# A change to a kernel

A Trainium2 kernel in raw Bass for eight cores. Each change is traced through the code before it is run; then its result is given, and at the end why.

## The inputs

From the reference program:

~~~python
kernel_name = 'mk_sandwich_d1_jaxref_2048_fb4429'
def setup_inputs(seed: int = 0):
    np.random.seed(seed)
    _w = jnp.asarray
    def _L0_attn_setup():
        import jax, jax.numpy as jnp
        import numpy as np
        DIM = 2048
        HEADS = 32
        WINDOW = 8
        B = 4
        N = 197
        def _local_mask(w, n):
            i = jnp.arange(n)[:, None]
            j = jnp.arange(n)[None, :]
            d = jnp.abs(i - j).astype(jnp.float32)
            in_win = (j >= i - w) & (j < i + w)
            return jnp.where(in_win, (w - d / 2.0) / w, 0.0)
        key = jax.random.key(seed)
        k1, k2, k3, k4 = jax.random.split(key, 4)
        x = jax.random.normal(k1, (B, N, DIM), dtype=jnp.float32)
        qkv_w = jax.random.normal(k2, (3 * DIM, DIM), dtype=jnp.float32) * 0.02
        proj_w = jax.random.normal(k3, (DIM, DIM), dtype=jnp.float32) * 0.02
        proj_b = jax.random.normal(k4, (DIM,), dtype=jnp.float32) * 0.02
        return {'x': x, 'qkv_w': qkv_w, 'proj_w': proj_w, 'proj_b': proj_b}
    _L0_attn_in = _L0_attn_setup()
    def _L0_ffn_setup():
        import jax, jax.numpy as jnp
        import numpy as np
        D_IN = 2048
        D_OUT = 2048
        EPS = 1e-05
        key = jax.random.key(seed)
        k_x, k_w = jax.random.split(key)
        x = jax.random.normal(k_x, (8, 2048, D_IN), dtype=jnp.float32)
        weight = jax.random.normal(k_w, (D_OUT, D_IN), dtype=jnp.float32)
        gamma = jnp.ones((D_OUT,), dtype=jnp.float32)
        beta = jnp.zeros((D_OUT,), dtype=jnp.float32)
        ln_weight = jnp.ones((D_IN,), dtype=jnp.float32)
        ln_bias = jnp.zeros((D_IN,), dtype=jnp.float32)
        return {'x': x, 'weight': weight, 'gamma': gamma, 'beta': beta, 'ln_weight': ln_weight, 'ln_bias': ln_bias}
    _L0_ffn_in = _L0_ffn_setup()
    _d = {
        "L0_attn_x": _L0_attn_in["x"],
        "L0_attn_qkv_w": _L0_attn_in["qkv_w"],
        "L0_attn_proj_w": _L0_attn_in["proj_w"],
        "L0_attn_proj_b": _L0_attn_in["proj_b"],
        "L0_ffn_weight": _L0_ffn_in["weight"],
        "L0_ffn_gamma": _L0_ffn_in["gamma"],
        "L0_ffn_beta": _L0_ffn_in["beta"],
        "L0_ffn_ln_weight": _L0_ffn_in["ln_weight"],
        "L0_ffn_ln_bias": _L0_ffn_in["ln_bias"],
    }
    _x0 = _d["L0_attn_x"]
    _d["L0_attn_x"] = jax.random.normal(jax.random.fold_in(jax.random.key(seed), 1), (1, 8192, 2048), dtype=_x0.dtype)
    del _x0
    return _d
~~~

## The kernel

This version passes the check below. Parts that the changes do not touch are left out, as marked.

~~~python
import numpy as np
import ml_dtypes
import concourse.bass as bass
import concourse.mybir as mybir
from concourse.bass_utils import run_bass_kernel_spmd
F32 = mybir.dt.float32
BF16 = mybir.dt.bfloat16
FP8 = mybir.dt.float8e4
U8 = mybir.dt.uint8
AF = mybir.ActivationFunctionType
ALU = mybir.AluOpType
AX = mybir.AxisListType
D = 2048
HD = 64
NCORES = 8
OWN = 1024
HALO = 8
NT = 8
TOK = OWN + 2 * HALO
KWIN = 144
KG = 347
SW = NT * KWIN
PSTEP = 5 * 128
NEG = -1.0e30
EPS = 1e-5
SEQ = 8192
NB = 512
HALFW = 8 * NB
FULLW = 16 * NB
VROW = 8 * 128
V_ITEMS = ([(0, vt) for vt in range(8)] + [(0, 8)] + [(1, vt) for vt in range(8)]
           + [(2, vt) for vt in range(8)] + [(2, 8)] + [(3, vt) for vt in range(8)])
STEPS = 64
LAG_S = 3
LAG_T = LAG_S + 3
QUERIES = 2 * KWIN
LEAD = 1
FFN0 = 1 + NT - LEAD
SLOTS = FFN0 + NT
NBANK = 6
HS = 1024
ATT_STRIPS = 27
class Count:
    def __init__(self, nc, name):
        self.sem = nc.alloc_semaphore(name)
        self.n = 0
    def on(self, inst):
        self.n += 1
        inst.then_inc(self.sem, 1)
        return self.n
def build_program():
    nc = bass.Bass("TRN2", target_bir_lowering=False)
    x_hbm = nc.dram_tensor("x_shard", [OWN + 2 * HALO, D], F32, kind="ExternalInput").ap()
    qk_strips = nc.dram_tensor("qk_strips", [32, 128, 16, 128], F32, kind="ExternalInput").ap()
    v_w = nc.dram_tensor("v_w", [4, 128, FULLW], F32, kind="ExternalInput").ap()
    proj_wt = nc.dram_tensor("proj_wt", [4, 128, FULLW], F32, kind="ExternalInput").ap()
    ffn_wt = nc.dram_tensor("ffn_wt", [D, D], F32, kind="ExternalInput").ap()
    bias_bc = nc.dram_tensor("bias_bc", [3, 128, D], F32, kind="ExternalInput").ap()
    lnwb_bc = nc.dram_tensor("lnwb_bc", [2, 128, D], BF16, kind="ExternalInput").ap()
    masks = nc.dram_tensor("masks", [2, 128, SW], BF16, kind="ExternalInput").ap()
    ident_in = nc.dram_tensor("ident", [128, 128], BF16, kind="ExternalInput").ap()
    y_hbm = nc.dram_tensor("y_scratch", [OWN, D], F32, kind="Internal").ap()
    sc_scr = nc.dram_tensor("sc_scr", [1], F32, kind="Internal").ap()
    out_hbm = nc.dram_tensor("out", [OWN, D], F32, kind="ExternalOutput").ap()
    def sem(name):
        return nc.alloc_semaphore(name)
# ... lines 67 to 69 left out
    at_lnp = at_attn + 32 * OWN
    at_wp = at_lnp + 8192
    at_lnT = at_wp + 32768
    at_v = at_lnT + 32 * TOK
    at_f = at_v + 16 * VROW * 2
    size_f = 69760
    nc.alloc_sbuf_tensor("arena", [128, at_f + size_f - nc.sbuf_base], U8)
    def place(name, cols, dtype, at, rows=128):
        return nc.alloc_sbuf_tensor_at(name, [rows, cols], dtype, offset=at)
    ident = place("identb", 128, BF16, at_small)
    rolled = place("rolledb", 128, BF16, at_small + 256)
# ... lines 81 to 93 left out
    fin = place("fin", 16, F32, at_small + 2528)
    Wp = place("Wp", 4 * FULLW, BF16, at_wp)
    xbuf = place("xbuf", 3 * D, F32, at_wp)
    xbuf3 = place("xbuf3", D, F32, at_f)
    xbuf4 = place("xbuf4", D, F32, at_f + 40960)
    xhalo = place("xhalo", D, F32, at_f + 51840)
    lnbf = place("lnbf", 2 * D, BF16, at_wp + 24576)
    lnT = place("lnT", 16 * TOK, BF16, at_lnT)
    VTOK = place("VTOK", 16 * VROW, BF16, at_v)
    Wf = place("Wf", 16 * VROW * 2, FP8, at_v)
    fwstage = place("fwstage", 2 * HS, F32, at_f)
    wbf = place("wbf", 4 * D, BF16, at_f + 8192)
    Vt = place("Vt", 16 * 4 * 128, BF16, at_f + 24576)
    KTz = place("KTz", 4 * TOK, BF16, at_f + 40960)
    pstrip = place("pstrip", 2 * PSTEP, BF16, at_f + 49280)
    vhal = place("vhal", NB, F32, at_f + 60032, rows=64)
    QT = place("QT", 2 * OWN, BF16, at_f + 51840)
    tstrip = place("tstrip", 12 * KWIN, F32, at_f + 55936)
    ptbuf = place("ptbuf", 8 * 128, BF16, at_f + 62848)
    ptail = place("ptail", 2 * 64, BF16, at_f + 64896)
    maskm = place("maskm", SW, BF16, at_f + 65152)
    maskb = place("maskb", SW, BF16, at_f + 67456)
    lnw = place("lnw", D, BF16, at_f + 8192)
    lnb = place("lnb", D, BF16, at_f + 12288)
    ymid = place("ymid", D, F32, at_f + 49152)
    junk = place("junk", D, BF16, at_wp + 57344)
    xre = place("xre", D, F32, at_f + 16384)
    abuf = place("abuf", 3 * D, F32, at_f + 24576)
    xnb = place("xnb", 2 * D, BF16, at_f + 57344)
    gam = place("gam", D, F32, at_wp)
    bet = place("bet", D, F32, at_wp + 8192)
    fbuf = place("fbuf", 3 * D, F32, at_wp + 16384)
    ybuf = place("ybuf", 2 * D, F32, at_wp + 40960)
    attnT3 = attnT[:].rearrange("p (k c) -> p k c", c=OWN)
    lnT3 = lnT[:].rearrange("p (k c) -> p k c", c=TOK)
    VTOK4 = VTOK[:].rearrange("p (h t c) -> p h t c", t=8, c=128)
    Vt4 = Vt[:].rearrange("p (h s c) -> p h s c", s=4, c=128)
    banks = [nc.alloc_psum_tensor(f"bank{i}", [128, NB], F32) for i in range(8)]
    vbanks = banks[0:4]
    tpx = [banks[4][:].bitcast(BF16), banks[5][:].bitcast(BF16)]
    qkbanks = banks[0:3]
    sbanks = banks[3:5]
    tbank = banks[5][:].bitcast(BF16)
    obank = banks[6]
    mbanks = [banks[7], banks[2], banks[0], banks[1], banks[3], banks[4]]
    tpe = [banks[5][:].bitcast(BF16), banks[6][:].bitcast(BF16)]
# ... lines 140 to 155 left out
    vt_clear = sem("v_ends_cleared")
    vt_made = sem("v_ends_made")
    def xs(u):
        slot = (u - 1) % 5
        if u == 0:
            return xhalo[:]
        return xbuf[:, slot * D:(slot + 1) * D] if slot < 3 else (xbuf3 if slot == 3 else xbuf4)[:]
    def ls(u):
        return lnbf[:, u % 2 * D:(u % 2 + 1) * D]
    def mvc(u, i, n=1):
        return mv[:, 4 * u + i:4 * u + i + n]
    def x_evac(u, half):
        src = tpx[half].rearrange("p (k c) -> p k c", c=128)
        parts = [(0, 0, 8), (64, 8 + OWN, 8)] if u == 0 else [(0, 8 + 128 * (u - 1), 128)]
        return [(lnT3[:, half * 8:(half + 1) * 8, do:do + wd], src[:, :, so:so + wd]) for so, do, wd in parts]
    def v_evac(n):
        ng, vt = V_ITEMS[n]
        return (VTOK4[:, 4 * ng:4 * ng + 4, vt, :], vbanks[n % 4][:].rearrange("p (h c) -> p h c", c=128))
    def v_end(ng, b, h2):
        p0 = 32 * (2 * (b % 2) + h2)
        return Vt4[p0:p0 + 16, 4 * ng:4 * ng + 4, b // 2, 64 * h2:64 * h2 + 64]
    def v_by_dve(n):
        return V_ITEMS[n][1] == 8 or n % 2 == 0
    def v_evacuated(n):
        count = len([i for i in range(n + 1) if v_by_dve(i) == v_by_dve(n)])
        return (v_evv if v_by_dve(n) else v_evs), count
    groups = [(0, 8, 512), (1, 0, KG), (1, KG, KG), (0, 520, 512), (1, 2 * KG, TOK - 2 * KG)]
    q_through = [1, 1, 1, 2, 2]
# ... lines 184 to 192 left out
    biased = sem("biased")
# ... lines 194 to 205 left out
    def step(g):
        return 0 <= g < STEPS
    def wslot(n):
        return wbf[:, (n % 4) * D:(n % 4 + 1) * D]
    def qt(ph):
        return QT[:, (ph % 2) * OWN:(ph % 2 + 1) * OWN]
    def ktz(ph):
        return KTz[:, (ph % 2) * 2 * TOK:(ph % 2 + 1) * 2 * TOK].rearrange("p (h c) -> p h c", c=TOK)
    def ts(g):
        return tstrip[:, (g % 3) * 4 * KWIN:(g % 3 + 1) * 4 * KWIN]
    def ts3(g):
        return ts(g).rearrange("p (u c) -> p u c", c=KWIN)
    def pu(g):
        return pstrip[:, (g % 2) * PSTEP:(g % 2) * PSTEP + 512].rearrange("p (u c) -> p u c", c=128)
    def p_ends(g):
        return pstrip[:, (g % 2) * PSTEP + 512:(g % 2 + 1) * PSTEP]
    def pt(g):
        return ptbuf[:, (g % 2) * 512:(g % 2 + 1) * 512]
    def pt_end(g, i):
        return ptail[64 * i:64 * i + 64, (g % 2) * 64 + 32 * i:(g % 2) * 64 + 32 * i + 32].rearrange(
            "p (h c) -> p h c", c=16)
    def window(mask_, g, i):
        b = 2 * (g % 4) + i
        return mask_[:, b * KWIN:(b + 1) * KWIN][:, None, :].broadcast_to([128, 2, KWIN])
    def neg_max(g):
        return soft[:, (g % 4) * 12:(g % 4) * 12 + 4]
    def total(g):
        return soft[:, (g % 4) * 12 + 4:(g % 4) * 12 + 8]
    def rtotal(g):
        return soft[:, (g % 4) * 12 + 8:(g % 4) * 12 + 12]
    def done_groups(G, half):
        return [n for n in range(5 * STEPS // 4) if step(G) and (16 * n + 15) // 10 == 2 * G + half]
    def o_out(g, h2):
        ph, i = divmod(g, 4)
        return (attnT[h2 * 64:h2 * 64 + 64, ph * OWN + 256 * i:ph * OWN + 256 * i + 256]
                .rearrange("p (b c) -> p b c", c=128),
                obank[h2 * 64:h2 * 64 + 64, :].rearrange("p (b h c) -> p b h c", h=2, c=128)[:, :, h2, :])
    def fw_strip(i):
        return ffn_wt[(i // 2) * 128:(i // 2 + 1) * 128, (i % 2) * HS:(i % 2 + 1) * HS]
    def fw_slot(i):
        return fwstage[:, (i % 2) * HS:(i % 2 + 1) * HS]
    def fw_sign(i):
        return Wf[:, (i // 2) * 2 * VROW + (i % 2) * HS:(i // 2) * 2 * VROW + (i % 2 + 1) * HS]
    def att_strip(G):
        kc, odd = divmod(G - 11, 4)
        i = 2 * kc + odd // 2
        return i if kc >= 0 and odd % 2 == 0 and i < ATT_STRIPS else None
    lead = [("p", t_, ng) for t_, ng in ((0, 0), (0, 1), (1, 0), (1, 1), (0, 2), (0, 3))]
    rest = [("p", t_, ng) for t_ in range(LEAD, NT) for ng in range(4) if ("p", t_, ng) not in lead]
    ffn = [("f", t_, ng) for t_ in range(NT) for ng in range(4)]
    order = lead + rest + ffn
    gidx = {g: i for i, g in enumerate(order)}
    early = [(i, kc) for i in range(4) for kc in range(14)]
    wp_in = [sem(f"p_w_in{ng}") for ng in range(4)]
    projb_in = sem("projb_in")
    lnp_in = [sem("lnw_in"), sem("lnb_in")]
    gb_in = [sem("gam_in"), sem("bet_in")]
    bank_mm = sem("t_bank_mm")
    evacd = sem("t_evacd")
    xre_in = sem("t_xre_in")
    a_sq = sem("t_a_sq")
    a_var = sem("t_a_var")
    a_rstd = sem("t_a_rstd")
    y_var = sem("t_y_var")
    y_rstd = sem("t_y_rstd")
    f_var = sem("t_f_var")
    f_rstd = sem("t_f_rstd")
    y_made = sem("t_y_made")
    y_out = sem("t_y_out")
    y_sq = sem("t_y_sq")
    xn_made = sem("t_xn_made")
    half_tr = sem("t_half_transposed")
    tev_v = sem("t_tr_evac_v")
    tev_s = sem("t_tr_evac_s")
# ... lines 280 to 295 left out
    s_own = Count(nc, "s_own")
    def sc(t_, i, n=1):
        return tst[:, t_ * 16 + i:t_ * 16 + i + n]
    def at(t_):
        return abuf[:, (t_ % 3) * D:(t_ % 3 + 1) * D]
    def xb(t_):
        return xnb[:, (t_ % 2) * D:(t_ % 2 + 1) * D]
    def ft(t_):
        return fbuf[:, (t_ % 3) * D:(t_ % 3 + 1) * D]
    def yt(t_):
        return ybuf[:, (t_ % 2) * D:(t_ % 2 + 1) * D]
    def bank(i):
        return mbanks[i % NBANK][:]
    def halfT(t_, half):
        return (attnT3[:, half * 8:(half + 1) * 8, 128 * t_:128 * t_ + 128],
                tpe[half].rearrange("p (k c) -> p k c", c=128))
    def block(ap, ng):
        return ap[:, ng * NB:(ng + 1) * NB]
    def tail_strips(s):
        return range(ATT_STRIPS + 3 * (s - 1), min(32, ATT_STRIPS + 3 * s)) if s >= 1 else range(0)
    def job(j):
        return 0 <= j < NT
    def turned(s):
        j = s - 2 if s < FFN0 else s - 3
        return j if job(j) and s != FFN0 else None
    with nc.Block() as blk:
        @blk.sync
        def _(q):
            q.dma_start(out=ident[:], in_=ident_in).then_inc(ident_in_sem, 16)
            q.wait_ge(halo_zero, 1)
            q.dma_start(out=xhalo[0:8, :], in_=x_hbm[0:8, :]).then_inc(x_in[0], 16)
            q.dma_start(out=xhalo[64:72, :], in_=x_hbm[OWN + HALO:OWN + 2 * HALO, :]).then_inc(x_in[0], 16)
            q.wait_ge(applied, 9)
            q.dma_start(out=maskm[:], in_=masks[0]).then_inc(mask_in[0], 16)
            q.dma_start(out=maskb[:], in_=masks[1]).then_inc(mask_in[1], 16)
            q.dma_start(out=projb[:], in_=bias_bc[0]).then_inc(projb_in, 16)
            for i in range(32):
                if i >= 2:
                    q.wait_ge(signed, i - 1)
                    q.wait_ge(amaxed, i - 1)
                q.dma_start(out=fw_slot(i), in_=fw_strip(i)).then_inc(fw_in[i % 2], 16)
            q.wait_ge(all_max, 1)
            q.dma_start(out=sc_scr[None, :], in_=srow[:]).then_inc(max_out, 16)
            q.wait_ge(max_out, 16)
            q.dma_start(out=scalev[:], in_=sc_scr[None, :].to_broadcast((128, 1))).then_inc(max_in, 16)
            q.wait_ge(bank_mm, gidx[("p", NT - 1, 3)] + 1)
            q.dma_start(out=gam[:], in_=bias_bc[1]).then_inc(gb_in[0], 16)
            q.dma_start(out=bet[:], in_=bias_bc[2]).then_inc(gb_in[1], 16)
            for t_ in range(NT):
                q.wait_ge(y_out, 16 * (t_ + 1))
                if t_ >= 2:
                    q.wait_ge(out_made, t_ - 1)
                q.dma_start(out=yt(t_), in_=y_hbm[128 * t_:128 * t_ + 128, :]).then_inc(y_in[t_ % 2], 16)
            for ng in range(4):
                q.wait_ge(out_made, NT + ng)
                q.dma_start(out=block(out_hbm[OWN - 128:OWN, :], ng), in_=block(ft(NT - 1), ng)).then_inc(last_out, 16)
            q.wait_ge(last_out, 64)
        @blk.gpsimd
        def _(g_):
            def load_x(u):
                if u >= 6:
                    g_.wait_ge(applied, u - 4)
                g_.dma_start(out=xs(u), in_=x_hbm[HALO + 128 * (u - 1):HALO + 128 * u, :]).then_inc(x_in[u], 16)
            def load_v(i, ng, c0, c1):
                g_.dma_start(out=vwbf[:, (ng % 2) * FULLW + c0:(ng % 2) * FULLW + c1],
                             in_=v_w[ng][:, c0:c1]).then_inc(vw_in[i], 16)
            def load_strip(n):
                if n >= 4:
                    g_.wait_ge(group_mm, 5 * (n // 2 - 1))
                g_.dma_start(out=wslot(n), in_=qk_strips[n // 2 + 16 * (n % 2)].rearrange("p k c -> p (k c)")
                             ).then_inc(qk_in[n % 4], 16)
            def load_proj(ng):
                g_.dma_start(out=Wp[:, ng * FULLW:(ng + 1) * FULLW], in_=proj_wt[ng]).then_inc(wp_in[ng], 16)
            def bias(g, i):
                g_.wait_ge(masked, 2 * g + i + 1)
                g_.tensor_add(ts3(g)[:, 2 * i:2 * i + 2, :], ts3(g)[:, 2 * i:2 * i + 2, :],
                              window(maskb, g, i)).then_inc(biased, 1)
# ... lines 373 to 380 left out
            for n in range(len(V_ITEMS)):
                if n == 9:
                    g_.wait_ge(tile_mm, 9)
                    load_v(3, 2, 0, FULLW)
                    load_strip(0)
                    load_strip(1)
                if n == 17:
                    g_.wait_ge(tile_mm, 17)
                    load_v(4, 3, 0, FULLW)
                    load_strip(2)
                    load_strip(3)
                    load_proj(0)
                    load_proj(1)
                ng, vt = V_ITEMS[n]
                if 1 <= vt < 8:
                    g_.wait_ge(*v_evacuated(n))
                    for h2 in range(2):
                        g_.tensor_copy(v_end(ng, vt - 1, h2), VTOK4[0:16, 4 * ng:4 * ng + 4, vt, 64 * h2:64 * h2 + 64]
                                       ).then_inc(vt_made, 1)
            g_.wait_ge(mask_in[1], 16)
            for G in range(STEPS + LAG_T):
                g, r_ = G - LAG_S, G - LAG_S - 2
                if step(G) and G % 4 in (1, 2) and 1 <= G // 4 < 15:
                    load_strip(2 * (G // 4 + 1) + G % 4 - 1)
                if G == STEPS:
                    g_.wait_ge(group_mm, 5 * STEPS // 4)
                    load_proj(2)
                    load_proj(3)
                    g_.dma_start(out=xre[:], in_=x_hbm[HALO:HALO + 128, :]).then_inc(xre_in, 16)
                    g_.dma_start(out=lnw[:], in_=lnwb_bc[0]).then_inc(lnp_in[0], 16)
                    g_.dma_start(out=lnb[:], in_=lnwb_bc[1]).then_inc(lnp_in[1], 16)
                if step(r_):
                    g_.wait_ge(recip, r_ + 1)
                    if r_ >= 2:
                        g_.wait_ge(p_tr, r_ - 1)
                    g_.tensor_mul(p_ends(r_).rearrange("p (u c) -> p u c", c=32)[:, :, 0:16], ts3(r_)[:, :, 128:KWIN],
                                  rtotal(r_)[:, :, None].broadcast_to([128, 4, 16]))
                    g_.tensor_mul(pu(r_), ts3(r_)[:, :, 0:128],
                                  rtotal(r_)[:, :, None].broadcast_to([128, 4, 128])).then_inc(normed, 1)
                if step(g):
                    bias(g, 0)
                    bias(g, 1)
            for s_ in range(1, SLOTS + 1):
# ... lines 424 to 426 left out
                j = s_ - 1
                if job(j):
                    g_.wait_ge(y_made, j + 1)
                    if j:
                        g_.wait_ge(y_out, 16 * j)
                    g_.dma_start(out=y_hbm[128 * j:128 * j + 128, :], in_=at(j)).then_inc(y_out, 16)
                    if j + 1 < NT:
                        g_.dma_start(out=xre[:], in_=x_hbm[HALO + 128 * (j + 1):HALO + 128 * (j + 2), :]
                                     ).then_inc(xre_in, 16)
                u = s_ - FFN0 - 1
                if 0 <= u < NT - 1:
                    g_.wait_ge(out_made, u + 1)
# ... lines 439 to 442 left out
        def _(t):
            def x_transposes(u):
                t.wait_ge(applied, u + 1)
                for half in range(2):
                    if u:
                        t.wait_ge(tx_v if half == 0 else tx_s, u)
                    for k8 in range(8):
                        kc = half * 8 + k8
                        last = t.transpose(tpx[half][:, k8 * 128:(k8 + 1) * 128],
                                           ls(u)[:, kc * 128:(kc + 1) * 128], ident[:])
                    last.then_inc(half_tx, 1)
            def v_bank_free(n):
                if n >= 4:
                    t.wait_ge(*v_evacuated(n - 4))
            def v_tile(n, k0, k1):
                ng, vt = V_ITEMS[n]
                if k0 == 0:
                    if vt == 0:
                        t.wait_ge(vw_in[0 if ng == 0 else ng + 1], 16)
                    t.wait_ge(tx_v, min(vt + 1, 8) + 1)
                    t.wait_ge(tx_s, min(vt + 1, 8) + 1)
                    v_bank_free(n)
                elif n == 0:
                    t.wait_ge(vw_in[1], 16)
                for kc in range(k0, k1):
                    last = t.matmul(vbanks[n % 4][:], lnT[:, kc * TOK + 128 * vt:kc * TOK + 128 * vt + 128],
                                    vwbf[:, (ng % 2) * FULLW + kc * NB:(ng % 2) * FULLW + (kc + 1) * NB],
                                    start=(kc == 0), stop=(kc == 15))
                if k1 == 16:
                    last.then_inc(tile_mm, 1)
# ... lines 473 to 486 left out
            def qk(n0, n1):
                for n in range(n0, n1):
# ... lines 489 to 491 left out
                    if kc == 0:
                        if gi < 2:
                            t.wait_ge(qk_in[(2 * ph + gi) % 4], 16 * ((2 * ph + gi) // 4 + 1))
                        if gg < 3:
                            t.wait_ge(*v_evacuated([32, 33, 30][gg]))
                        else:
                            p0, g0 = divmod(gg - 3, 5)
                            if groups[g0][0]:
                                t.wait_ge(k_evv, 3 * p0 + k_through[g0])
                                t.wait_ge(k_evs, 3 * p0 + k_through[g0])
                            else:
                                t.wait_ge(q_ev, 2 * p0 + q_through[g0])
                    last = t.matmul(qkbanks[gg % 3][:, 0:wd],
# ... lines 505 to 509 left out
            def scores(g, i):
                ph, b = g // 4, 2 * (g % 4) + i
                t.wait_ge(q_ev, 2 * ph + b // 4 + 1)
                t.wait_ge(k_evv, 3 * ph + (128 * b + KWIN - 1) // KG + 1)
                t.wait_ge(k_evs, 3 * ph + (128 * b + KWIN - 1) // KG + 1)
                if 2 * g + i >= 2:
                    t.wait_ge(masked, 2 * g + i - 1)
                elif i == 0:
                    t.wait_ge(*v_evacuated(31))
                t.matmul(sbanks[i][:, 0:QUERIES], qt(ph)[:, 128 * b:128 * b + 128],
                         ktz(ph)[:, :, 128 * b:128 * b + KWIN], start=True, stop=True).then_inc(score_mm, 1)
            def transposes(g):
                t.wait_ge(normed, g + 1)
                if g:
                    t.wait_ge(p_ev, g)
                for u in range(4):
                    t.transpose(tbank[:, u * 128:u * 128 + 128], pu(g)[:, u, :], ident[:])
                last = t.transpose(tbank[:, 512:640], p_ends(g), rolled[:])
                last.then_inc(p_tr, 1)
            def values(g):
                ph = g // 4
                t.wait_ge(p_ev, g + 1)
                if g:
                    t.wait_ge(o_evv, g)
                    t.wait_ge(o_evs, g)
                for i in range(2):
                    t.matmul(obank[:, i * 256:i * 256 + 256], VTOK4[:, ph, 2 * (g % 4) + i, :],
                             pt(g)[:, i * 256:i * 256 + 256], start=(i == 0), stop=False)
                last = t.matmul(obank[:].rearrange("p (u c) -> p u c", c=128)[:, :, 112:128], Vt4[:, ph, g % 4, :],
                                ptail[:, (g % 2) * 64:(g % 2) * 64 + 64], start=False, stop=True)
                last.then_inc(o_mm, 1)
            def tail_mm(i, k0, k1):
                stage, t_, ng = order[i]
                for kc in range(k0, k1):
                    if i < 4 and kc in (0, 14, 15):
                        t.wait_ge(o_evv, 4 * max(kc + 1, 14))
                        t.wait_ge(o_evs, 4 * max(kc + 1, 14))
                    if kc == 0:
                        if stage == "p" and t_ < 2:
                            t.wait_ge(wp_in[ng], 16)
                        if i >= NBANK:
                            t.wait_ge(evacd, i - NBANK + 1)
                        elif i == 1 or i == 3:
                            t.wait_ge(k_evv, 45 + k_through[i + 1])
                            t.wait_ge(k_evs, 45 + k_through[i + 1])
                        elif i == 2:
                            t.wait_ge(q_ev, 32)
                        elif i >= 4:
                            t.wait_ge(masked, 2 * STEPS + i - 5)
                    rhs = (Wp[:, (ng * 16 + kc) * NB:(ng * 16 + kc + 1) * NB] if stage == "p"
                           else Wf[:, kc * 2 * VROW + ng * NB:kc * 2 * VROW + (ng + 1) * NB])
                    last = t.matmul(bank(i), attnT[:, kc * OWN + 128 * t_:kc * OWN + 128 * t_ + 128], rhs,
                                    start=(kc == 0), stop=(kc == 15))
                if k1 == 16:
                    last.then_inc(bank_mm, 1)
            t.wait_ge(ident_in_sem, 16)
            x_transposes(0)
            x_transposes(1)
            for n in range(len(V_ITEMS)):
                if V_ITEMS[n][1] == 8:
                    v_halos(n)
                    continue
                v_tile(n, 0, 8)
                if n + 2 <= 8:
                    x_transposes(n + 2)
                v_tile(n, 8, 16)
            t.wait_ge(padded, 4)
            t.wait_ge(vt_made, 56)
            for G in range(STEPS + LAG_T):
                g, h = G - LAG_S, G - LAG_T
                def between(part):
                    if step(G):
                        qk(20 * G + 5 * part, 20 * G + 5 * part + 5)
                    else:
                        p = 4 * (G - STEPS) + part
                        for i, kc in early[p * 56 // (4 * LAG_T):(p + 1) * 56 // (4 * LAG_T)]:
                            tail_mm(i, kc, kc + 1)
                if step(h):
                    transposes(h)
                between(0)
                if step(g):
                    scores(g, 0)
                between(1)
                between(2)
                if step(g):
                    scores(g, 1)
                between(3)
                if step(h):
                    values(h)
            for i in range(4):
                tail_mm(i, 14, 16)
            for i in range(4, len(lead)):
                tail_mm(i, 0, 16)
            for s_ in range(1, SLOTS):
                stage, t_ = ("p", s_ - 1 + LEAD) if s_ < FFN0 else ("f", s_ - FFN0)
                if s_ == FFN0:
                    t.wait_ge(signed, 32)
                if stage == "f":
                    t.wait_ge(tev_v, t_ + 1)
                    t.wait_ge(tev_s, t_ + 1)
                for ng in range(4):
                    if gidx[(stage, t_, ng)] >= len(lead):
                        tail_mm(gidx[(stage, t_, ng)], 0, 16)
                    j = turned(s_)
                    if ng == (2 if s_ < FFN0 else 0) and j is not None:
                        t.wait_ge(xn_made, j + 1)
                        for half in range(2):
                            if j:
                                t.wait_ge(tev_v if half == 0 else tev_s, j)
                            for k8 in range(8):
                                kc = half * 8 + k8
                                last = t.transpose(tpe[half][:, k8 * 128:(k8 + 1) * 128],
                                                   xb(j)[:, kc * 128:(kc + 1) * 128], ident[:])
                            last.then_inc(half_tr, 1)
        @blk.scalar
        def _(s):
            def x_copy(u):
                s.wait_ge(half_tx, 2 * u + 2)
                for dst, src in x_evac(u, 1):
                    last = s.copy(dst, src)
                last.then_inc(tx_s, 1)
            def v_copy(n):
                s.wait_ge(tile_mm, n + 1)
                if V_ITEMS[n][1] == 8:
                    if n > 8:
                        s.wait_ge(*v_evacuated(8))
                    for i in range(2):
                        s.copy(vhal[32 * i:32 * i + 2 * HALO, :],
                               vbanks[n % 4][64 + 32 * i:64 + 32 * i + 2 * HALO, :]).then_inc(v_half, 1)
                    return
                dst, src = v_evac(n)
                s.copy(dst, src).then_inc(v_evs, 1)
            def k_copy(gg):
                ph, gi = divmod(gg, 5)
                is_k, c0, wd = groups[gi]
                if is_k:
                    s.wait_ge(group_mm, gg + 1)
                    if ph >= 2:
                        s.wait_ge(score_mm, 8 * (ph - 1))
                    s.copy(ktz(ph)[64:128, 1, c0:c0 + wd], qkbanks[gg % 3][64:128, 0:wd]).then_inc(k_evs, 1)
            def sign(i):
                if i < ATT_STRIPS:
                    s.wait_ge(o_mm, 4 * (i // 2 + 1))
                s.wait_ge(fw_in[i % 2], 16 * (i // 2 + 1))
                s.activation(fw_sign(i), fw_slot(i), AF.Sign, saturate=False).then_inc(signed, 1)
            def rstd(dst, src, n, ready, eps, scale=1.0):
                s.wait_ge(ready, n)
                s.wait_ge(s_own.sem, s_own.on(s.activation(dst, src, AF.Ln, bias=eps[:], scale=scale)))
                return s.activation(dst, dst, AF.Exp, scale=-0.5)
# ... lines 659 to 669 left out
            for G in range(STEPS + LAG_T + 1):
                m, h, o = G - LAG_S - 1, G - LAG_T, G - LAG_T - 1
                if step(h):
# ... lines 673 to 675 left out
                    s.copy(pt(h), tbank[:, 0:512])
                    for i in range(2):
                        last = s.copy(pt_end(h, i), tbank[64 * i:64 * i + 64, 512:528][:, None, :].broadcast_to([64, 2, 16]))
                    last.then_inc(p_ev, 1)
                if step(o):
                    s.wait_ge(o_mm, o + 1)
                    dst, src = o_out(o, 1)
                    s.copy(dst, src).then_inc(o_evs, 1)
                for gg in done_groups(G - 1, 1):
                    k_copy(gg)
                if step(m):
                    s.wait_ge(maxed, m + 1)
                    for u in range(4):
                        last = s.activation(ts3(m)[:, u, :], ts3(m)[:, u, :], AF.Exp, bias=neg_max(m)[:, u:u + 1],
                                            accum_out=total(m)[:, u:u + 1])
                    last.then_inc(exped, 1)
                for gg in done_groups(G, 0):
                    k_copy(gg)
                if att_strip(G) is not None:
                    sign(att_strip(G))
            def squares(s_, j):
                return xb(j) if s_ < FFN0 else junk[:]
            for s_ in range(1, SLOTS + 1):
                todo = list(tail_strips(s_))
                j, u = s_ - 1, s_ - FFN0 - 1
                if job(j):
                    s.wait_ge(evacd, gidx[("p", j, 3)] + 1)
                    if s_ < FFN0 and j >= 2:
                        s.wait_ge(half_tr, 2 * (j - 2) + 2)
                    elif s_ == FFN0:
                        s.wait_ge(bank_mm, 4 * NT)
                    elif s_ > FFN0:
                        s.wait_ge(y_sq, j)
                    s.activation(squares(s_, j), at(j), AF.Square, accum_out=sc(j, 4)).then_inc(a_sq, 1)
                for i in todo:
                    sign(i)
                if 0 <= u < NT - 1:
                    s.wait_ge(f_made, u + 1)
                    if job(j):
                        s.wait_ge(a_sq, j + 1)
                    elif j == NT:
                        s.wait_ge(y_sq, NT)
                    else:
                        s.wait_ge(f_sq, u)
                    s.activation(junk[:], ft(u), AF.Square, accum_out=sc(u, 14)).then_inc(f_sq, 1)
                if job(j):
                    rstd(sc(j, 7), sc(j, 6), j + 1, a_var, epsv).then_inc(a_rstd, 1)
                if 0 <= u < NT - 1:
                    rstd(sc(u, 14), sc(u, 14), u + 1, f_var, epsv).then_inc(f_rstd, 1)
                    s.wait_ge(f_bias, u + 1)
                    s.activation(ft(u), ft(u), AF.Identity, bias=sc(u, 15), scale=sc(u, 14)).then_inc(f_normed, 1)
                if u == NT - 2:
                    s.wait_ge(f_sq, NT - 1)
                    for ng in range(4):
                        s.wait_ge(last_made, ng + 1)
                        s.activation(block(junk, ng), block(ft(NT - 1), ng), AF.Square,
                                     accum_out=fin[:, 4 + ng:5 + ng]).then_inc(last_sq, 1)
                if u == NT - 1:
                    rstd(fin[:, 11:12], fin[:, 10:11], NT, f_var, epsv).then_inc(f_rstd, 1)
                    s.wait_ge(f_bias, NT)
                    s.wait_ge(y_in[u % 2], 16 * (u // 2 + 1))
                    for ng in range(4):
                        s.activation(block(yt(u), ng), block(yt(u), ng), AF.Identity,
                                     bias=fin[:, 12:13]).then_inc(last_y, 1)
                if turned(s_) is not None:
                    s.wait_ge(half_tr, 2 * turned(s_) + 2)
                    dst, src = halfT(turned(s_), 1)
                    s.copy(dst, src).then_inc(tev_s, 1)
                if job(j):
                    s.wait_ge(y_made, j + 1)
                    s.wait_ge(a_sq, j + 1)
                    if job(u):
                        s.wait_ge(f_sq, u + 1)
                    s.activation(squares(s_, j), at(j), AF.Square, accum_out=sc(j, 10)).then_inc(y_sq, 1)
                    rstd(sc(j, 12), sc(j, 12), j + 1, y_var, eps2, 1.0 + EPS).then_inc(y_rstd, 1)
        @blk.vector
        def _(v):
            def then(inst):
                v.wait_ge(v_own.sem, v_own.on(inst))
            def x_stats(u):
                v.wait_ge(x_in[u], 32 if u == 0 else 16)
                for c in range(4):
                    done = v_own.on(v.bn_stats(bnst[:, 24 * u + 6 * c:24 * u + 6 * c + 6],
                                               xs(u)[:, c * NB:(c + 1) * NB]))
                v.wait_ge(v_own.sem, done)
                v.bn_aggr(mvc(u, 0, 2), bnst[:, 24 * u:24 * u + 24]).then_inc(var_ready, 1)
            def x_copy(u):
                v.wait_ge(half_tx, 2 * u + 1)
                for dst, src in x_evac(u, 0):
                    last = v.tensor_copy(dst, src)
                last.then_inc(tx_v, 1)
            def v_copy(n):
                ng, vt = V_ITEMS[n]
                v.wait_ge(tile_mm, n + 1)
# ... lines 770 to 782 left out
            def mask(g, i):
                if i == 0 and g >= 3:
                    v.wait_ge(normed, g - 2)
                v.wait_ge(score_mm, 2 * g + i + 1)
                v.tensor_mul(ts3(g)[:, 2 * i:2 * i + 2, :], sbanks[i][:, 0:QUERIES].rearrange("p (h c) -> p h c", c=KWIN),
                             window(maskm, g, i)).then_inc(masked, 1)
            def qk_copy(gg):
                ph, gi = divmod(gg, 5)
                is_k, c0, wd = groups[gi]
                v.wait_ge(group_mm, gg + 1)
                if ph >= 2:
                    v.wait_ge(score_mm, 8 * (ph - 1))
                if is_k:
                    v.tensor_copy(ktz(ph)[0:64, 0, c0:c0 + wd], qkbanks[gg % 3][0:64, 0:wd]).then_inc(k_evv, 1)
                else:
                    v.tensor_copy(qt(ph)[:, c0 - 8:c0 - 8 + wd], qkbanks[gg % 3][:, 0:wd]).then_inc(q_ev, 1)
            def amax(i):
                v.wait_ge(fw_in[i % 2], 16 * (i // 2 + 1))
                v.reduce_max(amaxc[:, i:i + 1], fw_slot(i), axis=AX.X,
                             apply_absolute_value=True).then_inc(amaxed, 1)
# ... lines 803 to 829 left out
            for G in range(STEPS + LAG_T + 1):
# ... lines 831 to 847 left out
                if step(g):
                    mask(g, 1)
                if att_strip(G) is not None:
                    amax(att_strip(G))
            def evac(t_, ng):
                i = gidx[("p", t_, ng)]
                v.wait_ge(bank_mm, i + 1)
                v.scalar_tensor_tensor(at(t_)[:, ng * NB:(ng + 1) * NB], bank(i), 1.0,
                                       projb[:, ng * NB:(ng + 1) * NB], ALU.mult, ALU.add,
                                       accum_out=sc(t_, ng)).then_inc(evacd, 1)
            def evac_ffn(t_, ng):
                i = gidx[("f", t_, ng)]
                if ng == 0 and t_ >= 3:
                    v.wait_ge(out_done[t_ % 3], 16 * (t_ // 3))
                v.wait_ge(bank_mm, i + 1)
                v.tensor_mul(ft(t_)[:, ng * NB:(ng + 1) * NB], bank(i),
                             gam[:, ng * NB:(ng + 1) * NB]).then_inc(evacd, 1)
            def stats_of(total_, squares, mean, var, sq_sem, n, var_sem):
                then(v.tensor_scalar(mean, total_, 1.0 / D, None, ALU.mult))
                then(v.tensor_mul(total_, mean, mean))
                v.wait_ge(sq_sem, n)
                v.tensor_scalar(var, squares, 1.0 / D, total_, ALU.mult, ALU.subtract).then_inc(var_sem, 1)
            v.wait_ge(projb_in, 16)
            for stage, t_, ng in lead:
                evac(t_, ng)
            v.wait_ge(lnp_in[0], 16)
            v.wait_ge(lnp_in[1], 16)
            for s_ in range(1, SLOTS + 1):
                j, c, u, p = s_ - 1, s_ - 2, s_ - FFN0, s_ - FFN0 - 1
                def take(ng):
                    if s_ < FFN0:
                        if ng == 0 and s_ >= 3:
                            v.wait_ge(y_out, 16 * (s_ - 2))
                        if ("p", s_, ng) not in lead:
                            evac(s_, ng)
                    elif s_ < SLOTS:
                        evac_ffn(u, ng)
                    if u == NT - 1:
                        v.wait_ge(evacd, gidx[("f", u, ng)] + 1)
                        v.scalar_tensor_tensor(block(ft(u), ng), block(ft(u), ng), 1.0, block(bet, ng), ALU.mult, ALU.add,
                                               accum_out=fin[:, ng:ng + 1]).then_inc(last_made, 1)
                if s_ == 3:
                    v.wait_ge(amaxed, 32)
                    v.reduce_max(colmax[:], amaxc[:, 0:32], axis=AX.X).then_inc(col_max, 1)
                if job(c):
                    v.wait_ge(y_sq, c + 1)
                    then(v.scalar_tensor_tensor(ymid[:], at(c), sc(c, 11), lnw[:], ALU.subtract, ALU.mult))
                    v.wait_ge(y_rstd, c + 1)
                    if c >= 2:
                        v.wait_ge(half_tr, 2 * (c - 2) + 2)
                    v.scalar_tensor_tensor(xb(c), ymid[:], sc(c, 12), lnb[:], ALU.mult, ALU.add).then_inc(xn_made, 1)
                if s_ == FFN0:
                    v.wait_ge(max_in, 16)
                    v.wait_ge(gb_in[0], 16)
                    then(v.tensor_scalar(gam[:], gam[:], scalev[:], None, ALU.mult))
                    v.wait_ge(gb_in[1], 16)
                if job(j):
                    v.wait_ge(evacd, gidx[("p", j, 3)] + 1)
                    then(v.reduce_sum(sc(j, 9), sc(j, 0, 4), axis=AX.X))
                    stats_of(sc(j, 9), sc(j, 4), sc(j, 5), sc(j, 6), a_sq, j + 1, a_var)
                for i in tail_strips(s_):
                    amax(i)
                take(0)
                if p == NT - 1:
                    v.wait_ge(last_sq, 4)
                    v.wait_ge(last_made, 4)
                    then(v.reduce_sum(fin[:, 8:10], fin[:, 0:8].rearrange("p (a b) -> p a b", b=4), axis=AX.X))
                    then(v.tensor_scalar(fin[:, 13:15], fin[:, 8:10], 1.0 / D, None, ALU.mult))
                    then(v.tensor_mul(fin[:, 15:16], fin[:, 13:14], fin[:, 13:14]))
                    v.tensor_sub(fin[:, 10:11], fin[:, 14:15], fin[:, 15:16]).then_inc(f_var, 1)
                    v.wait_ge(f_rstd, NT)
                    then(v.tensor_mul(fin[:, 15:16], fin[:, 13:14], fin[:, 11:12]))
                    v.tensor_scalar(fin[:, 12:13], fin[:, 15:16], sc(p, 8), -1.0, ALU.add, ALU.mult).then_inc(f_bias, 1)
                    for ng in range(4):
                        v.wait_ge(last_y, ng + 1)
                        v.scalar_tensor_tensor(block(ft(p), ng), block(ft(p), ng), fin[:, 11:12], block(yt(p), ng),
                                               ALU.mult, ALU.add).then_inc(out_made, 1)
                    continue
                if job(p):
                    v.wait_ge(f_made, p + 1)
                    stats_of(sc(p, 13), sc(p, 14), sc(p, 15), sc(p, 14), f_sq, p + 1, f_var)
                if job(j):
                    v.wait_ge(a_rstd, j + 1)
                    v.tensor_mul(sc(j, 8), sc(j, 5), sc(j, 7))
                    v.wait_ge(xre_in, 16 * (j + 1))
                    v.wait_ge(a_sq, j + 1)
                    v.scalar_tensor_tensor(at(j), at(j), sc(j, 7), xre[:], ALU.mult, ALU.add,
                                           accum_out=sc(j, 9)).then_inc(y_made, 1)
                if job(p):
                    v.wait_ge(f_rstd, p + 1)
                    then(v.tensor_mul(sc(p, 15), sc(p, 15), sc(p, 14)))
                    v.tensor_scalar(sc(p, 15), sc(p, 15), sc(p, 8), -1.0, ALU.add, ALU.mult).then_inc(f_bias, 1)
                take(1)
                take(2)
                if turned(s_) is not None:
                    v.wait_ge(half_tr, 2 * turned(s_) + 1)
                    dst, src = halfT(turned(s_), 0)
                    v.tensor_copy(dst, src).then_inc(tev_v, 1)
                if job(j):
                    v.wait_ge(y_made, j + 1)
                    stats_of(sc(j, 9), sc(j, 10), sc(j, 11), sc(j, 12), y_sq, j + 1, y_var)
                if job(p):
                    v.wait_ge(y_in[p % 2], 16 * (p // 2 + 1))
                    v.wait_ge(f_normed, p + 1)
                    v.tensor_add(ft(p), ft(p), yt(p)).then_inc(out_made, 1)
                take(3)
                if 0 <= u < NT - 1:
                    v.wait_ge(evacd, gidx[("f", u, 3)] + 1)
                    v.scalar_tensor_tensor(ft(u), ft(u), 1.0, bet[:], ALU.mult, ALU.add,
                                           accum_out=sc(u, 13)).then_inc(f_made, 1)
    return nc
_NC_CACHE = {}
def column_blocks(w):
    return np.ascontiguousarray(w.T.reshape(16, 128, 4, NB).transpose(2, 1, 0, 3).reshape(4, 128, FULLW))
def _host_prep(L0_attn_x, L0_attn_qkv_w, L0_attn_proj_w, L0_attn_proj_b,
               L0_ffn_weight, L0_ffn_gamma, L0_ffn_beta, L0_ffn_ln_weight,
               L0_ffn_ln_bias):
    bf = ml_dtypes.bfloat16
    x = np.ascontiguousarray(np.asarray(L0_attn_x, dtype=np.float32)[0])
# ... lines 967 to 987 left out
    mask_list = []
    pcol = np.arange(128)[:, None]
    jcol = np.arange(KWIN)[None, :]
    for c in range(NCORES):
        mm = np.zeros((128, SW), np.float32)
# ... lines 993 to 1015 left out
def kernel(**inputs):
    in_maps = _host_prep(**inputs)
    if "nc" not in _NC_CACHE:
        _NC_CACHE["nc"] = build_program()
    nc = _NC_CACHE["nc"]
    res = run_bass_kernel_spmd(nc, in_maps, core_ids=list(range(NCORES)))
    out = np.concatenate([np.asarray(res.results[c]["out"]) for c in range(NCORES)], axis=0)
    return out.reshape(1, SEQ, D).astype(np.float32)
~~~

## The check

Each version is built for the chip and then run in the instruction-level simulator with its race detector on. The run must end, and the outputs must be finite and agree with the reference within bounds. A version can fail by a data race, a semaphore race, a deadlock, NaN or inf, wrong values, a read of memory that it has not written, or a refusal by the build. The simulator fills memory that was never written with NaN and refuses most reads of bytes that still belong to an earlier tile.

## Change 1, to the kernel above

~~~diff
--- before.py
+++ after.py
@@ -116,7 +116,7 @@
     lnw = place("lnw", D, BF16, at_f + 8192)
     lnb = place("lnb", D, BF16, at_f + 12288)
     ymid = place("ymid", D, F32, at_f + 49152)
-    junk = place("junk", D, BF16, at_wp + 57344)
+    junk = place("junk", D, BF16, at_f + 65536)
     xre = place("xre", D, F32, at_f + 16384)
     abuf = place("abuf", 3 * D, F32, at_f + 24576)
     xnb = place("xnb", 2 * D, BF16, at_f + 57344)
@@ -250,7 +250,7 @@
         kc, odd = divmod(G - 11, 4)
         i = 2 * kc + odd // 2
         return i if kc >= 0 and odd % 2 == 0 and i < ATT_STRIPS else None
-    lead = [("p", t_, ng) for t_, ng in ((0, 0), (0, 1), (1, 0), (1, 1), (0, 2), (0, 3))]
+    lead = [("p", t_, ng) for t_, ng in ((0, 0), (0, 1), (1, 0), (1, 1), (2, 0), (2, 1), (0, 2), (0, 3))]
     rest = [("p", t_, ng) for t_ in range(LEAD, NT) for ng in range(4) if ("p", t_, ng) not in lead]
     ffn = [("f", t_, ng) for t_ in range(NT) for ng in range(4)]
     order = lead + rest + ffn
@@ -316,8 +316,7 @@
     def job(j):
         return 0 <= j < NT
     def turned(s):
-        j = s - 2 if s < FFN0 else s - 3
-        return j if job(j) and s != FFN0 else None
+        return s - 3 if job(s - 3) else None
     with nc.Block() as blk:
         @blk.sync
         def _(q):
@@ -398,6 +397,7 @@
                         g_.tensor_copy(v_end(ng, vt - 1, h2), VTOK4[0:16, 4 * ng:4 * ng + 4, vt, 64 * h2:64 * h2 + 64]
                                        ).then_inc(vt_made, 1)
             g_.wait_ge(mask_in[1], 16)
+            g_.wait_ge(vt_made, 56)
             for G in range(STEPS + LAG_T):
                 g, r_ = G - LAG_S, G - LAG_S - 2
                 if step(G) and G % 4 in (1, 2) and 1 <= G // 4 < 15:
@@ -529,7 +529,9 @@
             def values(g):
                 ph = g // 4
                 t.wait_ge(p_ev, g + 1)
-                if g:
+                if g == 0:
+                    t.wait_ge(vt_made, 56)
+                else:
                     t.wait_ge(o_evv, g)
                     t.wait_ge(o_evs, g)
                 for i in range(2):
@@ -545,7 +547,7 @@
                         t.wait_ge(o_evv, 4 * max(kc + 1, 14))
                         t.wait_ge(o_evs, 4 * max(kc + 1, 14))
                     if kc == 0:
-                        if stage == "p" and t_ < 2:
+                        if stage == "p" and t_ < 3:
                             t.wait_ge(wp_in[ng], 16)
                         if i >= NBANK:
                             t.wait_ge(evacd, i - NBANK + 1)
@@ -574,7 +576,6 @@
                     x_transposes(n + 2)
                 v_tile(n, 8, 16)
             t.wait_ge(padded, 4)
-            t.wait_ge(vt_made, 56)
             for G in range(STEPS + LAG_T):
                 g, h = G - LAG_S, G - LAG_T
                 def between(part):
@@ -611,7 +612,7 @@
                     if gidx[(stage, t_, ng)] >= len(lead):
                         tail_mm(gidx[(stage, t_, ng)], 0, 16)
                     j = turned(s_)
-                    if ng == (2 if s_ < FFN0 else 0) and j is not None:
+                    if ng == 0 and j is not None:
                         t.wait_ge(xn_made, j + 1)
                         for half in range(2):
                             if j:
@@ -693,20 +694,14 @@
                     k_copy(gg)
                 if att_strip(G) is not None:
                     sign(att_strip(G))
-            def squares(s_, j):
-                return xb(j) if s_ < FFN0 else junk[:]
             for s_ in range(1, SLOTS + 1):
                 todo = list(tail_strips(s_))
                 j, u = s_ - 1, s_ - FFN0 - 1
                 if job(j):
                     s.wait_ge(evacd, gidx[("p", j, 3)] + 1)
-                    if s_ < FFN0 and j >= 2:
-                        s.wait_ge(half_tr, 2 * (j - 2) + 2)
-                    elif s_ == FFN0:
-                        s.wait_ge(bank_mm, 4 * NT)
-                    elif s_ > FFN0:
+                    if j:
                         s.wait_ge(y_sq, j)
-                    s.activation(squares(s_, j), at(j), AF.Square, accum_out=sc(j, 4)).then_inc(a_sq, 1)
+                    s.activation(junk[:], at(j), AF.Square, accum_out=sc(j, 4)).then_inc(a_sq, 1)
                 for i in todo:
                     sign(i)
                 if 0 <= u < NT - 1:
@@ -746,7 +741,7 @@
                     s.wait_ge(a_sq, j + 1)
                     if job(u):
                         s.wait_ge(f_sq, u + 1)
-                    s.activation(squares(s_, j), at(j), AF.Square, accum_out=sc(j, 10)).then_inc(y_sq, 1)
+                    s.activation(junk[:], at(j), AF.Square, accum_out=sc(j, 10)).then_inc(y_sq, 1)
                     rstd(sc(j, 12), sc(j, 12), j + 1, y_var, eps2, 1.0 + EPS).then_inc(y_rstd, 1)
         @blk.vector
         def _(v):
@@ -937,12 +932,12 @@
                     v.wait_ge(f_rstd, p + 1)
                     then(v.tensor_mul(sc(p, 15), sc(p, 15), sc(p, 14)))
                     v.tensor_scalar(sc(p, 15), sc(p, 15), sc(p, 8), -1.0, ALU.add, ALU.mult).then_inc(f_bias, 1)
-                take(1)
-                take(2)
                 if turned(s_) is not None:
                     v.wait_ge(half_tr, 2 * turned(s_) + 1)
                     dst, src = halfT(turned(s_), 0)
                     v.tensor_copy(dst, src).then_inc(tev_v, 1)
+                take(1)
+                take(2)
                 if job(j):
                     v.wait_ge(y_made, j + 1)
                     stats_of(sc(j, 9), sc(j, 10), sc(j, 11), sc(j, 12), y_sq, j + 1, y_var)
~~~

### Trace

1. The diff, in order.
 - `junk` moves from `at_wp + 57344` to `at_f + 65536` (4096 bytes).
 - `lead` grows from six to eight entries, adding (2,0),(2,1), so `gidx`, the `mbanks` use and the `evacd` thresholds shift.
 - `turned(s)` becomes s-3 for every slot.
 - GpSimd waits on its own `vt_made` before the attention loop.
 - `values(0)` waits `vt_made`, 56.
 - `tail_mm` waits `wp_in` for t_ < 3.
 - PE drops its `vt_made` wait before the loop.
 - Turned transposes always come after ng 0.
 - ScalarE's squares always write `junk`, with a `y_sq` wait in place of the `half_tr` and `bank_mm` waits.
 - VectorE does its turned copy before `take(1)`.

2. Placement of `junk`. It spans at_f+65536 to 69632, inside `size_f` = 69760. `xnb` is 57344 to 65536 and `ymid` ends at 57344, so neither overlaps. `maskm` (65152 to 67456) and `maskb` (67456 to 69760) do. Can the first Square write them while they are read? It waits `evacd` >= gidx(p,0,3)+1 = 8. VectorE reaches the evacuations after its last `mask`. GpSimd's last `bias` precedes the last normalisation, since exp(63) works on the biased strip and `recip` gates `normed`. PE's `transposes(63)` waits `normed`, 64, and the chain runs p_ev, o_mm, o_evv/o_evs 64, `bank_mm`, `evacd`. Both masks are dead by then. VectorE's `maxed` lines are left out; in the unchanged code they wait for `biased`, and `exped` and `recip` come after them.

3. New indices: (0,0)=0, (0,1)=1, (1,0)=2, (1,1)=3, (2,0)=4, (2,1)=5, (0,2)=6, (0,3)=7, (1,2)=8, (1,3)=9, (2,2)=10, (2,3)=11, (3,0)=12, and from there 4t+ng. FFN tile t starts at 32+4t. `early` still covers the same four groups.
 - Index 4 uses bank 3 and waits `masked` >= 127; index 5 uses bank 4 and waits 128. Those are mask(63,0) and mask(63,1), the last readers of these banks.
 - Index 6 returns to bank 7 with `evacd` >= 1; index 7 to bank 2 with 2.
 - VectorE evacuates 0..7 in `lead`, 8,9 in slot 1, 10,11 in slot 2, 12..15 in slot 3. PE issues the same sequence, since s_=1 runs only (1,2),(1,3) and s_=2 only (2,2),(2,3). Each `evacd` count therefore names its own group.

4. New early writes to `at(2)`: at_f+40960 to 49152, formerly `KTz` (40960 to 49280). Evac of index 4 waits `bank_mm` >= 5. PE matmuls complete in program order, as the Trainium skill's tensor-engine page states, so scores(63,1), the last `KTz` reader, is finished. It is the first use of slot 2, so no `y_out` wait is owed. `at(3)` reuses slot 0 at s_=3 behind `y_out` >= 16, and VectorE has waited `y_sq` by then. `wp_in[0]` and `wp_in[1]` already hold for t_=2, so the extra wait is harmless.

5. `turned`: slots 3..10 give tiles 0..7, each once and in order, slot 8 included (tile 5). The old rule gave 0..5 in slots 2..7 and 6,7 in slots 9,10. Does an FFN tile read `attnT` too soon? FFN tile t runs in slot 8+t and waits tev >= t+1; tile 0 is turned in slot 3 and tile 7 in slot 10, before slot 15. Does a turned copy overwrite projection inputs? Tile j's projection is finished by slot j, and its copy comes in slot j+3 behind `half_tr`. First use of banks 5 and 6: PE has waited `p_ev` 64 and, at kc 15, o_evv and o_evs 64, so both are free; tile j>0 waits the tev counts.

6. Could the new order make a cycle? VectorE makes xn for c=s-2 in slot s, and PE needs tile s-3 in slot s, made in VectorE slot s-1.
 - Slot 3: PE index 12 needs `evacd` >= 7, met by `lead`; then `xn_made` 1 from VectorE slot 2, which needs `y_sq` 1 from ScalarE slot 1. ScalarE slot 2 has no turned copy, so it does not wait for PE.
 - Slot 6: the xb write for c=4 waits `half_tr` >= 6, tile 2, turned in PE slot 5. PE gets there after index 20 (`evacd` >= 15, VectorE slot 3) with `xn_made` 3 from slot 4.
 - VectorE's copy before `take(1)` in slot 6 waits `half_tr` >= 7. PE needs index 24, `evacd` >= 19, made in slot 4, not anything of `take(1)` in slot 6. Indices 21..23 in PE slot 5 need at most 18.
 - Slot 8: PE waits `signed` 32, done by ScalarE slot 2, and tev 1; index 32 needs `evacd` 27, from slot 6. The copy of tile 5 then proceeds.
 - Slot 9: c=7 waits `half_tr` 12, tile 5, PE slot 8. Slot 10 turns tile 7. In slot 16 `turned` is None, so the `continue` skips no copy.
 No cycle appears.

7. ScalarE's `junk` writes. Tile j's first Square waits `y_sq` >= j, the increment of the previous `junk` writer; the second waits `a_sq` >= j+1. Slot 9 (j=8=NT) waits `y_sq` 8, later slots wait `f_sq` u, and the last blocks wait `f_sq` 7. The chain has no gap. The dropped `bank_mm` 32 wait protected `Wp`, which `junk` no longer touches; gam and bet loads wait for it on sync, and `fbuf` writes come after `bank_mm` 33.

8. The dropped `half_tr` wait on ScalarE protected `xb` from its squares. Now only VectorE writes `xb`, waiting `half_tr` 2(c-2)+2 for c >= 2. The first writes, c=0 and 1, fall on `tstrip`, `ptbuf`, `ptail` and the head of `maskm`, whose users ended before `bank_mm`, which VectorE has awaited. `xb` is written whole before any transpose reads it.

9. `vt_made`: 28 items with 1 <= vt < 8, two copies each, gives 56, all from GpSimd. Its own wait is met by its own earlier copies, which need V evacuations. Does PE read `Vt` early? The first reader is `values(0)`, which waits 56; later ones follow in order. Does something else lean on the removed wait? `vhal` (60032 to 62080) lies under `tstrip` slots 1 and 2, so mask(1) overwrites it. `v_copy` and `v_halos` are partly left out, yet all 56 `vt_made` increments are GpSimd copies from `VTOK`, and ScalarE's rewrite of `vhal` waits the VectorE count of item 8, which points to VectorE as its reader, ahead of its own masks. `sign` writes over `VTOK` behind `o_mm` for the attention strips, hence after `values(0)` and 56. GpSimd's new wait also puts its VTOK reads and Vt writes before its attention work.

10. Weighing up: counts, banks, slots and buffer lifetimes all agree. The riskiest new access is the `junk` write over the two masks, closed by the `evacd` wait of 8 behind the o_evv/o_evs 64 chain; next is the early `at(2)` evacuation, closed by `bank_mm` >= 5. The residual doubt is the left-out halo lines. The forecast is a pass.

Verdict before the run: it passes the check (chance of passing: 90 in 100).

### Result

The version passed the check. It also gave the right result on a Trainium2 chip.

## Why change 1 passed

A near version failed with a data race:

~~~text
RaceCondition: Serialization hazard (Pool instruction with Q7 core 0 writing SBUF partitions 32-47 then Pool instruction with Q7 core 2 writing SBUF partitions 32-47): the earlier instruction is Pool instruction #79 and engine Pool is only synchronized with Pool instructions through #4 when the current instruction issues; two Q7 cores both reading, or both writing, the same 16 SBUF partitions at the same time can corrupt data and hang the Pool engine (seen on trn2 hardware). Make the Pool engine wait for the earlier instruction's completion before it issues the current one.
Earlier instruction:
[cut]
~~~

From that version to this one:

~~~diff
--- before.py
+++ after.py
@@ -398,4 +398,5 @@
                                        ).then_inc(vt_made, 1)
             g_.wait_ge(mask_in[1], 16)
+            g_.wait_ge(vt_made, 56)
             for G in range(STEPS + LAG_T):
                 g, r_ = G - LAG_S, G - LAG_S - 2
~~~

The easiest thing to break was the order inside Pool, when PE's `t.wait_ge(vt_made, 56)` left the place before the attention loop. `v_end` starts at `p0 = 32 * (2 * (b % 2) + h2)`, so for even `b` and `h2` 1 a 16-partition copy writes partitions 32-47. Q7 cores are counted from the operand's start partition, so core 0 does it; the last copy (`vt` 7, `b` 6) is such a one. In a 128-partition `tensor_add` or `tensor_mul`, core 2 writes 32-47.

In the kernel before the change, PE's early wait held back `scores`, hence `masked`, hence `bias(0, 0)`. With the wait moved into `values(0)`, that chain no longer covers Pool's own copies.

The near version lacks only `g_.wait_ge(vt_made, 56)` in the Pool stream and fails with exactly core 0 then core 2 on 32-47, with Pool synchronized only through #4. The later instruction is cut from the message; it is likely `bias(0, 0)`, the first Pool compute of the loop. The added wait orders all 28 × 2 = 56 copies before it.

The rule on two cores writing the same 16 partitions comes from the message. The Trainium skill's GPSIMD page supports the basis: consecutive Pool instructions are no barrier between Q7 cores.

The trace in hindsight. The forecast was right, but the trace only partly reached the reason. Step 9 asked "Does something else lean on the removed wait?" and looked at `vhal` and `VTOK`. It noted that GpSimd's new wait puts its Vt writes "before its attention work", without seeing that this order is required: core 0 and core 2 both write partitions 32-47. That is an omission; The recounts hold: `evacd` 8, `masked` 127 and 128, `half_tr` 12, 56 copies.

Step 9's account of `vhal` rested on the partly left-out `v_copy` and `v_halos` and on a guess at its reader. The pass settles that doubt for the simulator, and the chip run gave the right result.

To carry over. When a semaphore wait is moved later on one engine, check which other engine's own instructions it ordered through a chain; on Pool, compare the start partitions of neighbouring instructions, since a copy starting at partition 32 and a full 128-partition operation use different Q7 cores for partitions 32-47.
